# A change to a kernel

A Trainium2 kernel in raw Bass. Each change is traced through the code before it is run; then its result is given, and at the end why.

## The inputs

From the reference program:

~~~python
kernel_name = 'mk_vit_tower_cls_d2_tok_img768_r4_384d76'
~~~

The reference program's inputs, by name, type and shape:

~~~text
x: float32 [4, 3, 512, 192]
cls_tok: float32 [1, 1, 192]
L0_tok_freq_bands: float32 [6]
L0_tok_W: float32 [192, 6912]
L0_attn_norm1_w: float32 [192]
L0_attn_w_in: float32 [192, 780]
L0_attn_conv_w: float32 [384, 4]
L0_attn_w_bc: float32 [384, 96]
L0_attn_D_skip: float32 [6]
L0_attn_w_out: float32 [384, 192]
L0_attn_norm2_w: float32 [192]
L0_attn_ff_w1: float32 [192, 768]
L0_attn_ff_b1: float32 [768]
L0_attn_ff_w2: float32 [768, 192]
L0_attn_ff_b2: float32 [192]
L0_ffn_ln1_g: float32 [192]
L0_ffn_ln1_b: float32 [192]
L0_ffn_in_proj_w: float32 [576, 192]
L0_ffn_in_proj_b: float32 [576]
L0_ffn_out_proj_w: float32 [192, 192]
L0_ffn_out_proj_b: float32 [192]
L0_ffn_ln2_g: float32 [192]
L0_ffn_ln2_b: float32 [192]
L0_ffn_router_w: float32 [8, 192]
L0_ffn_router_b: float32 [8]
L0_ffn_w1: float32 [8, 192, 768]
L0_ffn_b1: float32 [8, 768]
L0_ffn_w2: float32 [8, 768, 192]
L0_ffn_b2: float32 [8, 192]
L1_attn_W: float32 [4, 192, 192]
L1_attn_b: float32 [4, 192]
L1_attn_bn_gamma: float32 [4, 192]
L1_attn_bn_beta: float32 [4, 192]
L1_attn_bn_mean: float32 [4, 192]
L1_attn_bn_var: float32 [4, 192]
L1_ffn_gumbel_weights: float32 [3]
L1_ffn_n1l_g: float32 [192]
L1_ffn_n1l_b: float32 [192]
L1_ffn_n1s_g: float32 [192]
L1_ffn_n1s_b: float32 [192]
L1_ffn_w_qkv: float32 [192, 576]
L1_ffn_w_proj: float32 [192, 192]
L1_ffn_b_proj: float32 [192]
L1_ffn_n2l_g: float32 [192]
L1_ffn_n2l_b: float32 [192]
L1_ffn_n2s_g: float32 [192]
L1_ffn_n2s_b: float32 [192]
L1_ffn_w_fc1: float32 [192, 768]
L1_ffn_b_fc1: float32 [768]
L1_ffn_w_fc2: float32 [768, 192]
L1_ffn_b_fc2: float32 [192]
~~~

## The kernel

This version passes the check below. Parts that the changes do not touch are left out, as marked.

~~~python
from contextlib import ExitStack
import numpy as np
import concourse.bass as bass
from concourse import mybir
ALU = mybir.AluOpType
ACT = mybir.ActivationFunctionType
F32 = mybir.dt.float32
F16 = mybir.dt.float16
X = mybir.AxisListType.X
BATCH, SEQ, D = 4, 512, 192
T = SEQ + 1
NT = BATCH * T
TT = 114
NTILE = NT // TT
CW = 3 * TT
NCH = NT // CW
DH = D // 2
NW = SEQ * 3 * D * BATCH // (BATCH * SEQ)
NB2 = 12
HEADS, HD = 12, 16
FF = 4 * D
NF = FF // 128
EXPERTS = 8
DIN, SH, ST, SP = 384, 6, 8, 64
L = 57
NC1 = T // L
# ... lines 27 to 32 stand in the diff
CONST = {}
def _constants():
    p = np.arange(128)
    parts = [("ident", np.eye(128))]
    row_h, row_z, row_n = p // 16, (p // 8) % 2, p % 8
    parts.append(("bd", (row_h[:, None] == (np.arange(DIN) // SP)[None]) & (p < 96)[:, None]))
    q = np.arange(96)
    swap = np.zeros((128, 96))
    swap[q, (q // 16) * 16 + (1 - (q // 8) % 2) * 8 + q % 8] = 1
    parts.append(("swap", swap))
# ... lines 43 to 47 left out
    parts.append(("rank", np.broadcast_to(EXPERTS - np.arange(EXPERTS), (128, EXPERTS))))
    at, cols = 0, []
    for name, a in parts:
        CONST[name] = (at, a.shape[1])
        at += a.shape[1]
        cols.append(np.asarray(a, np.float32))
    return np.ascontiguousarray(np.concatenate(cols, 1))
CONSTANTS = _constants()
class Own:
    def __init__(self, eng, sem):
        self.eng, self.sem, self.n = eng, sem, 0
    def did(self, ins):
        self.n += 1
        ins.then_inc(self.sem, 1)
        return ins
    def wait(self, but=0):
        if self.n > but:
            self.eng.wait_ge(self.sem, self.n - but)
class Core:
    def __init__(self, nc, ins):
        self.nc, self.ins, self.sems = nc, ins, []
        self.stored = nc.alloc_semaphore("out_stored")
        self.pair = [nc.alloc_psum_tensor(f"banks{2 * i}{2 * i + 1}", [128, 1024], F32) for i in range(4)]
        self.bank = [self.pair[i // 2][:, i % 2 * 512:(i % 2 + 1) * 512] for i in range(8)]
    def sem(self, name):
        self.sems.append(self.nc.alloc_semaphore(name))
        return self.sems[-1]
# ... lines 75 to 79 left out
    def sb(self, ctx, name, shape, dt=F32):
        return ctx.enter_context(self.nc.sbuf_tensor(name, shape, dt))
    def const(self, name, rows=128):
        at, n = CONST[name]
        return self.consts[0:rows, at:at + n]
def bc(ap, shape):
    return ap.broadcast_to(shape)
def load_shared(c, out_ctx):
# ... lines 88 to 90 left out
    c.hN = c.sb(out_ctx, "hN", [128, NTILE, D])
# ... lines 92 to 94 left out
        def _(sp):
            sp.dma_start(c.consts[:, :], c.ins["consts"]).then_inc(loaded, 16)
            sp.wait_ge(loaded, 16)
        @block.vector
        def _(dve):
            dve.memset(c.ones[:, :], 1.0).then_inc(ones_set, 1)
            dve.wait_ge(ones_set, 1)
def layer_buffers(c, ctx):
    c.xN = c.sb(ctx, "xN", [128, NTILE, D])
    c.xT = c.sb(ctx, "xT", [DH + 1, 2, NT])
    ones_row = c.sem("ones_row")
    with c.nc.Block() as block:
        @block.vector
        def _(dve):
            dve.memset(c.xT[DH:DH + 1, :, :], 1.0).then_inc(ones_row, 1)
# ... lines 110 to 121 stand in the diff
            w_in, raw_in, f_in = c.sem("tok_w_in"), c.sem("raw_in"), c.sem("freq_in")
            tp, ev = c.sem("tok_transposed"), [c.sem("tok_copied_v"), c.sem("tok_copied_s")]
            zero_set = c.sem("cls_columns_zeroed")
            jobs = []
            for i in range(BATCH):
                for k, (c0, n) in enumerate(CC):
                    jobs.append(("raw", i, k, n))
# ... lines 129 to 134 stand in the diff
                    for b in range(BATCH):
                        sp.dma_start(raw[:, b, :, :], c.ins["x"][b].rearrange("c n d -> (c n d)").rearrange(
# ... lines 137 to 156 stand in the diff
                            c0 = CC[a][0]
# ... lines 158 to 199 stand in the diff
                own = Own(dve, vown)
                own.did(dve.memset(halfpi[:, :], HALF_PI))
# ... lines 202 to 211 stand in the diff
                    own.did(dve.tensor_scalar(fm[0:m, :], fy[0:m, :], MAGIC, MAGIC, ALU.add, ALU.subtract))
                    own.wait()
                    if n >= 2:
                        dve.wait_ge(used, 2 * (n - 1))
                    own.did(dve.tensor_tensor(fr[0:m, s, :], fy[0:m, :], fm[0:m, :], ALU.subtract))
                    own.wait()
                    dve.scalar_tensor_tensor(fa[0:m, s, :], fr[0:m, s, :], -1.0, fr[0:m, s, :], ALU.mult, ALU.max).then_inc(rest, 1)
                    if n == per:
                        write_h(0)
# ... lines 221 to 247 stand in the diff
                                  start=True, stop=True).then_inc(accd, 1)
            @block.sync
            def _(sp):
                sp.wait_ge(out_v, 18)
                for b in range(BATCH):
                    t, r = divmod(b * T, TT)
                    sp.dma_start(c.hN[r:r + 1, t, :], c.ins["cls_tok"][0]).then_inc(cls_in, 16)
                sp.wait_ge(cls_in, 16 * BATCH)
def stats(dve, own, c, src, st, mv):
    for i in range(NTILE):
        own.did(dve.bn_stats(st[0:TT, i, :], src[0:TT, i, :]))
# ... lines 259 to 262 left out
class Split:
    def __init__(self, c, ctx, name):
        self.x = c.sb(ctx, name + "_x", [128, 2, NT])
        self.h = c.sb(ctx, name + "_halves", [128, 4, NT], F16)
# ... lines 267 to 269 left out
def norm(c, name, outer, kind, gains, biases=None, residual=False, split=None):
    nc = c.nc
    with ExitStack() as ctx:
# ... lines 273 to 281 left out
        tp, ev = c.sem(name + "_transposed"), [c.sem(name + "_cp_v"), c.sem(name + "_cp_s")]
        n_dma = len(gains or []) + len(biases or [])
        halves = len(gains) if gains else 1
        src = yN if kind else c.xN
# ... lines 286 to 295 left out
        high, low = c.sem(name + "_high"), [c.sem(name + "_low_v"), c.sem(name + "_low_p")]
        out = split.x if split else c.xT
        with nc.Block() as block:
            @block.sync
            def _(sp):
                for i, g in enumerate((gains or []) + (biases or [])):
                    at = i if i < halves else 2 + i - halves
                    for o in range(2):
                        for p0, c0, k in spans[o]:
                            sp.dma_start(gb[p0:p0 + k, at, o:o + 1], c.ins[g][c0:c0 + k].rearrange("(p a) -> p a", a=1),
                                         allow_slow_non_contiguous=True).then_inc(gb_in, 16)
                if n_dma:
                    sp.wait_ge(gb_in, 16 * n_dma)
            def copy_out(eng, par):
                if n_dma:
                    eng.wait_ge(gb_in, 16 * n_dma)
                for n in range(2 * NCH):
# ... lines 313 to 318 left out
                    eng.wait_ge(tp, n + 1)
                    dst, ps = out[0:rows, o, ch * CW:(ch + 1) * CW], c.bank[n % 8][0:rows, 0:CW]
# ... lines 321 to 335 left out
                    ins.then_inc(ev[par], 1)
                    if split and par == 1:
                        eng.wait_ge(ev[0], ch + 1)
                        eng.wait_ge(ev[1], ch + 1)
                        cols = slice(ch * CW, (ch + 1) * CW)
                        eng.copy(split.h[:, 0:2, cols], split.x[:, :, cols]).then_inc(high, 1)
            def low_part(eng, ch, o):
                eng.wait_ge(high, ch + 1)
                cols, r = slice(ch * CW, (ch + 1) * CW), (128, 64)[o]
                eng.tensor_tensor(split.h[0:r, 2 + o, cols], split.x[0:r, o, cols], split.h[0:r, o, cols],
                                  ALU.subtract).then_inc(low[o], 1)
            @block.gpsimd
            def _(pool):
                if split:
                    for ch in range(NCH):
                        low_part(pool, ch, 1)
            @block.vector
            def _(dve):
                own = Own(dve, own_s)
                done = 0
                def rstd(e):
                    nonlocal done
                    dve.tensor_scalar(ve[0:TT, :], var, e, None, ALU.add).then_inc(var_ready, 1)
# ... lines 359 to 369 left out
                if outer and kind is None:
                    for i in range(NTILE):
                        dve.tensor_scalar(c.xN[0:TT, i, :], c.hN[0:TT, i, :], mv[0:TT, i, 0:1],
                                          rs[0:TT, i:i + 1], ALU.subtract, ALU.mult).then_inc(y_ready, 1)
                elif outer:
# ... lines 375 to 385 left out
                    for i in range(NTILE):
                        dve.tensor_scalar(yN[0:TT, i, :], c.hN[0:TT, i, :], mv[0:TT, i, 0:1],
                                          rs[0:TT, i:i + 1], ALU.subtract, ALU.mult).then_inc(y_ready, 1)
# ... lines 389 to 409 left out
            def _(act):
# ... lines 411 to 413 left out
                if both:
                    act.wait_ge(shift_ready, 1)
                    for i in range(NTILE):
                        act.activation(c.xN[0:TT, i, :], c.hN[0:TT, i, :], ACT.Identity, bias=sc[0:TT, 1, i:i + 1],
                                       scale=sc[0:TT, 0, i:i + 1]).then_inc(x_ready, 1)
                copy_out(act, 1)
            @block.tensor
            def _(pe):
                for n in range(2 * NCH):
                    ch, o = divmod(n, 2)
                    if n >= 8:
                        pe.wait_ge(ev[n % 2], (n - 8) // 2 + 1)
                    pe.wait_ge(y_ready, 3 * ch + 3)
                    for i in range(3):
                        for p0, c0, k in spans[o]:
                            ps = c.bank[n % 8][p0:p0 + k, i * TT:(i + 1) * TT]
                            y, idn = src[0:TT, 3 * ch + i, c0:c0 + k], c.const("ident", TT)[:, 0:TT]
# ... lines 431 to 454 left out
def to_tokens(c, name, loads, terms, row, into=None, spike=None):
# ... lines 456 to 459 left out
    with nc.Block() as block:
        @block.sync
        def _(sp):
            for dst, src in loads:
                sp.dma_start(dst, src).then_inc(w_in, 16)
        @block.gpsimd
        def _(pool):
            if row is not None:
                for i in range(NTILE):
                    pool.tensor_tensor(into[0:TT, i, :], into[0:TT, i, :], row(i), ALU.add).then_inc(biased, 1)
        @block.tensor
        def _(pe):
            if loads:
                pe.wait_ge(w_in, 16 * len(loads))
            for i in range(NTILE):
                if i >= 8:
                    pe.wait_ge(added, i - 7)
                ps = c.bank[i % 8][0:TT, 0:D]
# ... lines 478 to 481 left out
        def _(dve):
            for i in range(NTILE):
# ... lines 484 to 486 left out
                ps, x = c.bank[i % 8][0:TT, 0:D], into[0:TT, i, :]
# ... lines 488 to 492 left out
def mixer_project(c, sg, vT, coef):
# ... lines 494 to 496 left out
    with ExitStack() as ctx:
# ... lines 498 to 500 left out
        par = c.sb(ctx, "params", [128, NBC * SH, 2])
# ... lines 502 to 504 left out
        proj, ev = c.sem("mix_projected"), [c.sem("mix_v_copied"), c.sem("mix_gate_done")]
# ... lines 506 to 508 left out
        jobs = [(g, m, b, s) for b in range(BATCH) for s in range(3) for m in range(3) for g in (1, 0)]
        with nc.Block() as block:
            @block.sync
            def _(sp):
                sp.dma_start(w[:, :, :], c.ins["L0_attn_w_in"].rearrange("(o p) n -> p o n", p=DH)).then_inc(w_in, 16)
                sp.dma_start(cw[:, :, :], c.ins["L0_attn_conv_w"].rearrange("(k p) t -> p k t", p=128)
                             ).then_inc(cw_in, 16)
# ... lines 516 to 605 left out
def mixer_responses(c, ctx, coef, gs, ab, zx, de):
# ... lines 607 to 617 left out
    tp, ev, rest_ev = c.sem("G_transposed"), [c.sem("G_copied_v"), c.sem("G_copied_s")], c.sem("resp_copied")
    P = LANES
    jobs = [(q, t0) for t0 in range(0, L, 4) for q in range(2)]
    with nc.Block() as block:
        def copy_out(eng, copy, par):
            for n, (q, t0) in enumerate(jobs):
                if par is not None and n % 2 != par:
                    continue
                k = min(4, L - t0)
                eng.wait_ge(tp, n + 1)
                copy(gs[0:L, t0:t0 + k, q * P:(q + 1) * P],
                     c.bank[n % 6][0:L, 0:k * P].rearrange("p (a b) -> p a b", a=k)).then_inc(ev[0 if par is None else par], 1)
# ... lines 630 to 673 left out
        def _(act):
            copy_out(act, act.copy, 1)
        @block.tensor
        def _(pe):
            idn = c.const("ident", P)[:, 0:P]
# ... lines 679 to 702 left out
def mixer_bc(c, ctx, vT, gs, ab, zx, acT, bw):
# ... lines 704 to 712 left out
    tp, ev = c.sem("bc_transposed"), [c.sem("bc_copied_v"), c.sem("bc_copied_s")]
    per = [min(5, NBC - 5 * i) for i in range(8)]
    jobs = [(kind, i) for kind in range(3) for i in range(0, NBC, 8)]
    with nc.Block() as block:
        @block.sync
        def _(sp):
            sp.dma_start(w[:, :, :], c.ins["L0_attn_w_bc"].rearrange("(k p) n -> p k n", p=128)).then_inc(w_in, 16)
        @block.tensor
        def _(pe):
# ... lines 722 to 729 left out
            for n, (kind, i) in enumerate(jobs):
# ... lines 731 to 734 left out
                for j in range(i, i + k):
                    src = (bcn[0:L, kind, j * SH:(j + 1) * SH, :].rearrange("p a b -> p (a b)") if kind < 2 else
# ... lines 737 to 740 left out
        def copy_out(eng, copy, par):
            for n, (kind, i) in enumerate(jobs):
                if n % 2 != par:
                    continue
                k = min(8, NBC - i)
                rows = 48 if kind < 2 else 96
                eng.wait_ge(tp, n + 1)
                dst = c.xT[0:48, kind, i * L:(i + k) * L] if kind < 2 else acT[:, i * L:(i + k) * L]
                copy(dst, c.bank[n % 8][0:rows, 0:k * L]).then_inc(ev[par], 1)
        @block.scalar
        def _(act):
            for i in range(8):
                act.wait_ge(done, i + 1)
                n = per[i] * 96
                act.activation(ac[0:L].rearrange("p a b c -> p (a b c)")[:, i * 480:i * 480 + n],
                               c.bank[i][0:L, 0:n], ACT.Square).then_inc(sq, 1)
            act.wait_ge(sm, 1)
            act.activation(sr[0:L, :], ss[0:L, :], ACT.Sqrt).then_inc(rt, 1)
            copy_out(act, act.copy, 1)
        @block.vector
        def _(dve):
# ... lines 762 to 765 left out
            dve.tensor_scalar(ss[0:L, :], ss[0:L, :], 1e-12, None, ALU.add).then_inc(sm, 1)
# ... lines 767 to 769 left out
            for i in range(8):
                k = per[i] * SH
                dve.tensor_tensor(bcn[0:L, :, i * 30:i * 30 + k, :].rearrange("p z g n -> p g z n"),
                                  c.bank[i][0:L, 0:k * 2 * ST].rearrange("p (g z n) -> p g z n", z=2, n=ST),
                                  ss[0:L, i * 60:i * 60 + 2 * k].rearrange("p (g z) -> p g z", z=2).unsqueeze(3)
                                  .broadcast_to((L, k, 2, ST)), ALU.mult).then_inc(nd, 1)
            dve.wait_ge(nd, 8)
            for z in range(2):
                dve.tensor_tensor(ac[0:L, :, z, :], bcn[0:L, 1, :, :],
                                  ab[0:L, z, :].unsqueeze(2).broadcast_to((L, NG, ST)), ALU.mult).then_inc(nd, 1)
# ... lines 780 to 783 left out
def mixer_chain(c, ctx, sg, vT, gs, acT, bw, de):
# ... lines 785 to 797 left out
    steps = [(ch, b, b * NC1 + ch) for ch in range(NC1) for b in range(BATCH)]
    last = N - BATCH
    with nc.Block() as block:
        @block.sync
        def _(sp):
            for e in range(2):
                for k in range(3):
                    h = 2 * k + e
                    sp.dma_start(dsk[64 * e:64 * e + 64, k:k + 1], c.ins["L0_attn_D_skip"][h:h + 1].rearrange(
                        "(a n) -> a n", a=1).broadcast_to((64, 1))).then_inc(d_in, 16)
        @block.gpsimd
        def _(pool):
            for n, (ch, b, bc_) in enumerate(steps):
                if n >= 2:
                    pool.wait_ge(cb_done, n - 1)
                pool.tensor_tensor(cbd[:, n % 2, :, :],
                                   c.xT[0:48, 1, bc_ * L:(bc_ + 1) * L].unsqueeze(1).broadcast_to((48, SH, L)),
                                   c.const("h48", 48).unsqueeze(2).broadcast_to((48, SH, L)),
                                   ALU.mult).then_inc(cbd_ready, 1)
        @block.scalar
        def _(act):
            for n in range(N):
                act.wait_ge(u_t, n + 1)
                if n >= 2:
                    act.wait_ge(y_done, n - 1)
                    act.wait_ge(s_done, min(n - 1, last))
                act.copy(u[0:L, n % 2, :], c.bank[n % 2][0:L, 0:DIN]).then_inc(u_ready, 1)
# ... lines 825 to 869 left out
        def _(dve):
            own = Own(dve, own_s)
            def prepare(n):
                ch, b, bc_ = steps[n]
                if n < last:
                    if n >= 2:
                        dve.wait_ge(s_done, n - 1)
                    own.did(dve.tensor_scalar(tm[:, n % 2, :], c.const("ident", 96)[:, 0:96],
                                              de[:, 0, bc_:bc_ + 1], None, ALU.mult))
                    own.wait()
                    dve.scalar_tensor_tensor(tm[:, n % 2, :], c.const("swap", 96), de[:, 1, bc_:bc_ + 1],
                                             tm[:, n % 2, :], ALU.mult, ALU.add).then_inc(tm_ready, 1)
# ... lines 882 to 890 left out
            for n, (ch, b, bc_) in enumerate(steps):
                if n + 1 < N:
                    prepare(n + 1)
                if n < last:
# ... lines 895 to 897 left out
                    dve.tensor_tensor(state[:, b, ch % 2, :], c.bank[6 + n % 2][0:96, 0:DIN], c.const("bd", 96),
                                      ALU.mult).then_inc(s_ready, 1)
                dve.wait_ge(y_done, n + 1)
                for k in range(3):
                    dve.scalar_tensor_tensor(yd[:, n % 2, k, :], vT[:, k, bc_ * L:(bc_ + 1) * L], dsk[:, k:k + 1],
                                             c.bank[4 + n % 2][:, k * L:(k + 1) * L], ALU.mult, ALU.add
# ... lines 904 to 907 left out
def mlps(c, name, x, variants, func):
    nc = c.nc
    with ExitStack() as ctx:
        w1f = c.sb(ctx, name + "_w1_in", [128, 2, FF])
        w2f = c.sb(ctx, name + "_w2_in", [128, NF, D])
        w1 = c.sb(ctx, name + "_w1", [128, 2, 3, FF], F16)
        w2 = c.sb(ctx, name + "_w2", [128, 2, NF, 2, D], F16)
        b1 = c.sb(ctx, name + "_b1", [128, 2, NF])
        b2 = c.sb(ctx, name + "_b2", [128, 2, D])
        hid = c.sb(ctx, name + "_hidden", [128, 2, NF, CW])
        hh = c.sb(ctx, name + "_hidden_halves", [128, 2, 2, NF, CW], F16)
        part = c.sb(ctx, name + "_sum", [128, 2, D])
        w1_in, w2_in = c.sem(name + "_w1_loaded"), c.sem(name + "_w2_loaded")
        b_in = [c.sem(name + "_b_in0"), c.sem(name + "_b_in1")]
        w_high, w_split = c.sem(name + "_w_high"), c.sem(name + "_w_split")
        up, act_done, high, low, down, own_s, added = (
            c.sem(name + q) for q in ("_up", "_act", "_high", "_low", "_down", "_part_own", "_added"))
        jobs = [(v, ch) for v, va in enumerate(variants) for ch in va["chunks"]]
        first, final = {}, {}
        for n, (v, ch) in enumerate(jobs):
            first.setdefault(v, n)
            final[v] = n
        F2 = NF // 2
        with nc.Block() as block:
            @block.sync
            def _(sp):
                for v, va in enumerate(variants):
                    s = v % 2
                    if v:
                        sp.wait_ge(w_split, 3 * v)
                    w = va["w1"]
                    sp.dma_start(w1f[:, 0, :], w[0:128, :]).then_inc(w1_in, 16)
                    for p in (0, 64):
                        sp.dma_start(w1f[p:p + 64, 1, :], w[128:D, :]).then_inc(w1_in, 16)
                    sp.dma_start(w2f[:, :, :], va["w2"].rearrange("(f p) n -> p f n", p=128)).then_inc(w2_in, 16)
                    if v >= 2:
                        sp.wait_ge(act_done, NF * (final[v - 2] + 1))
                        sp.wait_ge(added, 3 * (final[v - 2] + 1))
                    sp.dma_start(b1[:, s, :], va["b1"].rearrange("(f p) -> p f", p=128),
# ... lines 947 to 953 stand in the diff
                        (w1[64:128, s, 1, :], w1f[64:128, 1, :], w1[64:128, s, 1, :], 1),
                        (w2[:, s, :, 1, :], w2f[:, :, :], w2[:, s, :, 0, :], 2)]
                if hi_eng is not None:
                    if v >= 2:
# ... lines 958 to 974 stand in the diff
                    v, ch = jobs[n]
                    s, terms = v % 2, variants[v]["terms"]
                    if n == first[v]:
                        pe.wait_ge(w_split, 3 * (v + 1))
                    for f in range(NF):
                        m = n * NF + f
                        if m >= 4:
                            pe.wait_ge(act_done, m - 3)
                        for k, (ws, xs, rows) in enumerate(terms):
# ... lines 984 to 988 left out
                for n, (v, ch) in enumerate(jobs):
                    if n + 1 < len(jobs):
                        up_proj(n + 1)
                    s, cols = v % 2, variants[v]["n"]
                    pe.wait_ge(low, F2 * (n + 1))
                    for i in range(3):
# ... lines 995 to 997 left out
                        ps = c.bank[4 + m % 4][0:TT, 0:2 * cols].rearrange("p (z n) -> p z n", z=2)
                        t = slice(i * TT, (i + 1) * TT)
                        for f in range(NF):
                            def high_products():
                                return pe.matmul(ps, hh[:, n % 2, 0, f, t], w2[:, s, f, :, 0:cols],
                                                 start=(f == 0), stop=(f == NF - 1), skip_group_check=True)
                            if f == 0:
                                high_products()
                            pe.matmul(ps[:, 0, :], hh[:, n % 2, 1, f, t], w2[:, s, f, 0, 0:cols],
                                      start=False, stop=False, skip_group_check=True)
                            if f:
                                ins = high_products()
# ... lines 1010 to 1016 stand in the diff
                    if n >= 2:
                        act.wait_ge(low, F2 * (n - 1))
                        act.wait_ge(down, 3 * (n - 1))
                    for f in range(NF):
# ... lines 1021 to 1027 stand in the diff
            @block.vector
            def _(dve):
                own = Own(dve, own_s)
                split_weights(0, None, None, dve)
                def low_parts(n):
                    for f in range(0, NF, 2):
                        dve.wait_ge(high, F2 * n + f // 2 + 1)
                        if n >= 2 and f == 0:
                            dve.wait_ge(down, 3 * (n - 1))
                        dve.tensor_tensor(hh[:, n % 2, 1, f:f + 2, :], hid[:, n % 2, f:f + 2, :],
                                          hh[:, n % 2, 0, f:f + 2, :], ALU.subtract).then_inc(low, 1)
                low_parts(0)
                for n, (v, ch) in enumerate(jobs):
                    if n + 1 < len(jobs):
                        low_parts(n + 1)
                    cols, gain = variants[v]["n"], variants[v]["gain"]
                    if n == first[v]:
                        dve.wait_ge(b_in[v % 2], 32 * (v // 2 + 1))
                    for i in range(3):
# ... lines 1047 to 1055 stand in the diff
                        if gain is None:
                            ins = dve.tensor_tensor(y, q, y, ALU.add)
                        else:
                            ins = dve.scalar_tensor_tensor(y, q, gain(t), y, ALU.mult, ALU.add)
                        ins.then_inc(added, 1)
def qkv(c, name, source, bias, q2, kT, v):
    nc = c.nc
    E2 = 64
    with ExitStack() as ctx:
        w = c.sb(ctx, name + "_w", [DH + 1, 2, 3 * D])
        wrow = c.sb(ctx, name + "_rows", [DH, 6, D]) if bias is not None else None
        parts = c.sb(ctx, name + "_parts", [128, 2, 2, HEADS, E2], F16)
        idh = c.sb(ctx, name + "_ident", [128, 128], F16)
        names = ("_w_in", "_b_in", "_set", "_w_turned", "_placed", "_proj", "_proj_v", "_high", "_low", "_again",
                 "_turned", "_k_out", "_q_out", "_v_out")
        (w_in, b_in, init, wt, placed, pqk, pv, high, low, again, turned, k_out, q_out, v_out) = (
# ... lines 1072 to 1074 left out
        def cols(n):
# ... lines 1076 to 1079 left out
        with nc.Block() as block:
            @block.sync
            def _(sp):
                if bias is None:
                    sp.dma_start(w[0:DH, :, :], source.rearrange("(o p) n -> p o n", p=DH)).then_inc(w_in, 16)
                else:
                    sp.dma_start(wrow[:, :, :], source.rearrange("(a p) n -> p a n", p=DH)).then_inc(w_in, 16)
                    sp.dma_start(w[DH:DH + 1, 1, :], bias.rearrange("(a n) -> a n", a=1)).then_inc(b_in, 16)
            @block.gpsimd
            def _(pool):
                pool.memset(parts[:, :, 0, :, :], 0.0).then_inc(init, 1)
                pool.memset(parts[:, :, 1, :, :], 0.0).then_inc(init, 1)
                pool.tensor_copy(idh[:, :], c.const("ident")).then_inc(init, 1)
# ... lines 1093 to 1095 left out
                for n in range(N):
                    m = cols(n)[1]
                    pool.wait_ge(high, n + 1)
# ... lines 1099 to 1102 left out
            def _(pe):
# ... lines 1104 to 1115 left out
                def project(n):
                    at, m = cols(n)
                    if n >= 2:
                        pe.wait_ge(low, 2 * (n - 1))
# ... lines 1120 to 1132 left out
                for n in range(N):
# ... lines 1134 to 1136 left out
                    pe.wait_ge(low, 2 * n + 2)
# ... lines 1138 to 1151 left out
            def _(act):
                act.wait_ge(init, 5)
                for n in range(N + 1):
                    if n < N:
# ... lines 1156 to 1160 left out
                        act.copy(parts[0:m, n % 2, :, :, 0:HD],
                                 c.bank[n % 2][0:m, 0:2 * D].rearrange("p (z h e) -> p z h e", z=2, e=HD)
                                 ).then_inc(high, 1)
# ... lines 1164 to 1173 left out
            def _(dve):
# ... lines 1175 to 1182 left out
                for n in range(N + 1):
                    if n < N:
                        at, m = cols(n)
                        dve.wait_ge(high, n + 1)
                        ps = c.bank[n % 2][0:m, 0:2 * D].rearrange("p (z h e) -> p z h e", z=2, e=HD)
                        for z, to in ((0, 16), (1, 33)):
                            dve.tensor_tensor(parts[0:m, n % 2, z, :, to:to + HD], ps[:, z, :, :],
                                              parts[0:m, n % 2, z, :, 0:HD], ALU.subtract).then_inc(low, 1)
# ... lines 1191 to 1197 left out
def attention(c, name, q2, kT, v, aT):
    nc = c.nc
    NK = len(KT)
    HALF = T // 2 + 1
    START = (0, T - HALF)
    scale = HD ** -0.5
    groups = [(b, j) for b in range(BATCH) for j in range(3)]
    G = len(groups)
    with ExitStack() as ctx:
# ... lines 1207 to 1240 left out
        with nc.Block() as block:
            @block.gpsimd
            def _(pool):
                pool.tensor_copy(idh[:, :], c.const("ident")).then_inc(init, 1)
                pool.memset(mexp[:, :, :, :, :], 0.0).then_inc(init, 1)
                pool.memset(mx[:, :, :, :, :], 0.0).then_inc(init, 1)
            @block.tensor
            def _(pe):
                pe.wait_ge(init, 3)
                def ring_unit(at):
                    kind, g, i = ring[at]
# ... lines 1252 to 1383 left out
def heads_out(c, name, aT, weights):
    nc = c.nc
    with ExitStack() as ctx:
# ... lines 1387 to 1391 left out
        with nc.Block() as block:
            @block.gpsimd
            def _(pool):
                pool.memset(oT[DH:DH + 1, :, :, :], 1.0).then_inc(ones, 1)
# ... lines 1396 to 1427 left out
            def _(act):
                for i in range(NTILE):
                    act.wait_ge(turned, i + 1)
                    if i >= 2:
                        act.wait_ge(done, i - 1)
                    act.copy(oT[0:DH, i % 2, :, :], c.bank[3 + i % 2][0:DH, 0:2 * TT].rearrange("p (k t) -> p k t", k=2)
                             ).then_inc(channels, 1)
            @block.vector
            def _(dve):
                def add(i):
# ... lines 1438 to 1440 left out
                for i in range(NTILE):
                    dve.wait_ge(tokens, i + 1)
                    ps = c.bank[i % 3][0:TT, 0:3 * 128].rearrange("p (h e) -> p h e", e=2 * HD)
# ... lines 1444 to 1458 left out
    w_in, b_in, tp, placed = (c.sem("outp_w" + x) for x in ("_in", "_bias_in", "_turned", "_placed"))
    with nc.Block() as block:
        @block.sync
        def _(sp):
            sp.dma_start(row[:, :, :], c.ins["L0_ffn_out_proj_w"].rearrange("(a p) n -> p a n", p=DH)
                         ).then_inc(w_in, 16)
            sp.dma_start(w[DH:DH + 1, 1, :], c.ins["L0_ffn_out_proj_b"].rearrange("(a n) -> a n", a=1)
                         ).then_inc(b_in, 16)
            sp.wait_ge(b_in, 16)
        @block.vector
        def _(dve):
            for o in range(2):
                dve.wait_ge(tp, o + 1)
                dve.tensor_copy(w[0:DH, o, :], c.bank[o][0:DH, 0:D]).then_inc(placed, 1)
        @block.tensor
        def _(pe):
            pe.wait_ge(w_in, 16)
            for o in range(2):
                for a in range(2):
                    ins = pe.transpose(c.bank[o][0:DH, a * DH:(a + 1) * DH], row[:, a, o * DH:(o + 1) * DH],
                                       c.const("ident", DH)[:, 0:DH])
                ins.then_inc(tp, 1)
    heads_out(c, "outp", aT, lambda i: w)
def route(c, x, comb):
    nc = c.nc
    E = EXPERTS
    with ExitStack() as ctx:
# ... lines 1486 to 1493 left out
        w_in, tp, placed, done = c.sem("router_in"), c.sem("router_turned"), c.sem("router_placed"), c.sem("logits")
        own_s, shifted, exped = c.sem("route_own"), c.sem("logits_shifted"), c.sem("router_exp")
        with nc.Block() as block:
            @block.sync
            def _(sp):
                sp.dma_start(row[:, :], c.ins["L0_ffn_router_w"]).then_inc(w_in, 16)
                sp.dma_start(rb[:, :], c.ins["L0_ffn_router_b"].rearrange("(a n) -> a n", a=1)).then_inc(w_in, 16)
# ... lines 1501 to 1515 left out
            def _(act):
                act.wait_ge(shifted, 1)
                act.activation(pr[0:TT, :, :], lg[0:TT, :, :], ACT.Exp).then_inc(exped, 1)
            @block.vector
            def _(dve):
# ... lines 1521 to 1529 left out
                P, L_, R, TOP = pr[0:TT], lg[0:TT], tie[0:TT], top[0:TT]
# ... lines 1531 to 1575 left out
        wT = c.sb(ctx, "sp_wT", [DH + 1, 4, 2, D])
# ... lines 1577 to 1601 left out
                def _(act):
                    act.wait_ge(var_r, 2)
                    act.activation(pc[:, 2, :, :], pc[:, 1, :, :], ACT.Sqrt).then_inc(sq_r, 1)
                    act.activation(pr[:, 5, :], pr[:, 4, :], ACT.Sqrt).then_inc(sq_r, 1)
# ... lines 1606 to 1632 left out
                def _(pe):
                    pe.wait_ge(scaled, 8)
                    for n in range(8):
                        w, o = divmod(n, 2)
                        for a in range(2):
                            ins = pe.transpose(c.bank[n][0:DH, a * DH:(a + 1) * DH], wr[:, w, a, o * DH:(o + 1) * DH],
                                               c.const("ident", DH)[:, 0:DH])
                        ins.then_inc(tp, 1)
# ... lines 1641 to 1644 left out
        jobs = kjobs + qjobs + cjobs + xjobs
# ... lines 1646 to 1677 left out
            def _(pool):
                pool.memset(x3[DH:DH + 1, :, :], 1.0).then_inc(x3_ones, 1)
# ... lines 1680 to 1705 left out
        def _(sp):
            sp.dma_start(w[0:DH, 0, :, :], c.ins["L1_ffn_w_proj"].rearrange("(k p) n -> p k n", p=DH)
                         ).then_inc(w_in, 16)
            sp.dma_start(w[DH:DH + 1, 0, 1, :], c.ins["L1_ffn_b_proj"].rearrange("(a n) -> a n", a=1)
                         ).then_inc(w_in, 16)
# ... lines 1711 to 1739 left out
        def _(dve):
            for k in range(3):
                s = slice(6 * k, 6 * k + 6)
                dve.tensor_tensor(c.hN[0:TT, s, :], c.hN[0:TT, s, :], c.xN[0:TT, s, :], ALU.add).then_inc(summed, 1)
        @block.sync
        def _(sp):
            view = out.rearrange("b t d -> (b t) d").rearrange("(i p) d -> p i d", p=TT)
            for k in range(3):
                s = slice(6 * k, 6 * k + 6)
                sp.wait_ge(summed, k + 1)
                sp.dma_start(view[:, s, :], c.hN[0:TT, s, :]).then_inc(stored, 16)
            sp.wait_ge(stored, 48)
# ... lines 1752 to 1757 left out
        def _(sp):
            sp.dma_start(g[:, :], c.ins["L1_ffn_gumbel_weights"].rearrange("(a n) -> a n", a=1).broadcast_to((128, 3))
                         ).then_inc(g_in, 16)
            sp.wait_ge(g_in, 16)
# ... lines 1762 to 1808 left out
    arrays, ins = {}, {}
# ... lines 1810 to 1812 left out
        ins[name] = nc.dram_tensor(f"in_{name}_dram", a.shape, _mybir.dt.from_np(a.dtype), kind="ExternalInput").ap()
# ... lines 1814 to 1817 left out
~~~

## The check

Each version is built for the chip and then run in the instruction-level simulator with its race detector on. The run must end, and the outputs must be finite and agree with the reference within bounds. A version can fail by a data race, a semaphore race, a deadlock, NaN or inf, wrong values, a read of memory that it has not written, or a refusal by the build. The simulator fills memory that was never written with NaN and refuses most reads of bytes that still belong to an earlier tile.

## Change 1, to the kernel above

~~~diff
--- before.py
+++ after.py
@@ -27,6 +27,7 @@
 NBC = NT // L
 LANES = NBC * SH // 2
 KT = [(k * TT, min(TT, T - k * TT)) for k in range((T + TT - 1) // TT)]
+W_SCALE = 64.0
 MAGIC = 12582912.0
 TWO_PI = 6.283185
 HALF_PI = 1.5707963
@@ -110,12 +111,13 @@
 def tok_features(c):
     nc = c.nc
     NCC = 5
+    REST = NW % 128
     CC = [(k * 128, min(128, NW - k * 128)) for k in range(NCC)]
     HALF = NT // 2
     with ExitStack() as ctx:
-        wT = c.sb(ctx, "tok_wT", [128, NCC, NB2, D])
+        wT = c.sb(ctx, "tok_wT", [128, 2, NCC, NB2, D], F16)
         rT = c.sb(ctx, "raw_T", [128, NCC, NT])
-        freq = c.sb(ctx, "freq", [128, 6])
+        freq = c.sb(ctx, "freq", [128, 9])
         with ExitStack() as early:
             w = c.sb(early, "tok_w", [DH, 2, NW * NB2])
             raw = c.sb(early, "raw", [128, 4, 4, NW])
@@ -129,6 +131,11 @@
             for k, (c0, n) in enumerate(CC):
                 for f in range(0, NB2, 2):
                     jobs.append(("w", k, f, n))
+            kind_of = [job[0] for job in jobs]
+            def read_out(n):
+                if kind_of[n] == "w":
+                    return ev[0], 2 * kind_of[:n + 1].count("w")
+                return ev[1], kind_of[:n + 1].count("raw")
             with nc.Block() as block:
                 @block.sync
                 def _(sp):
@@ -137,20 +144,29 @@
                             "(i p w) -> p i w", p=128, w=NW)).then_inc(raw_in, 16)
                     for o in range(2):
                         sp.dma_start(w[:, o, :], c.ins["L0_tok_W"][o * DH:(o + 1) * DH, :]).then_inc(w_in, 16)
-                    sp.dma_start(freq[:, :], c.ins["L0_tok_freq_bands"].rearrange(
-                        "(a n) -> a n", a=1).broadcast_to((128, 6))).then_inc(f_in, 16)
-                    sp.wait_ge(f_in, 16)
+                    bands = c.ins["L0_tok_freq_bands"].rearrange("(a n) -> a n", a=1)
+                    sp.dma_start(freq[:, 0:6], bands.broadcast_to((128, 6))).then_inc(f_in, 16)
+                    for e in range(2):
+                        sp.dma_start(freq[e * REST:(e + 1) * REST, 6:9],
+                                     c.ins["L0_tok_freq_bands"].rearrange("(n e) -> e n", e=2)[e:e + 1, :]
+                                     .broadcast_to((REST, 3)), allow_slow_non_contiguous=True).then_inc(f_in, 16)
+                    sp.wait_ge(f_in, 48)
                 @block.tensor
                 def _(pe):
                     pe.wait_ge(raw_in, 16 * BATCH)
+                    idn = c.const("ident")
                     for n, (kind, a, k, m) in enumerate(jobs):
                         if n >= 8:
-                            pe.wait_ge(ev[n % 2], (n - 8) // 2 + 1)
+                            pe.wait_ge(*read_out(n - 8))
+                        bank = c.bank[n % 8]
                         if kind == "raw":
+                            c0 = CC[k][0]
                             for i in range(4):
-                                c0 = CC[k][0]
-                                ins = pe.transpose(c.bank[n % 8][0:m, i * 128:(i + 1) * 128],
-                                                   raw[:, a, i, c0:c0 + m], c.const("ident"))
+                                src = raw[:, a, i, c0:c0 + m]
+                                ins = pe.transpose(bank[0:m, i * 128:(i + 1) * 128], src, idn)
+                                if m < 128:
+                                    ins = pe.matmul(bank[m:2 * m, i * 128:(i + 1) * 128], src, idn,
+                                                    start=True, stop=True)
                         else:
                             if n == BATCH * NCC:
                                 pe.wait_ge(w_in, 32)
@@ -158,42 +174,55 @@
                             for f in range(2):
                                 for o in range(2):
                                     s = c0 * NB2 + k + f
-                                    ins = pe.transpose(
-                                        c.bank[n % 8][0:m, (f * 2 + o) * DH:(f * 2 + o + 1) * DH],
-                                        w[:, o, s:s + (m - 1) * NB2 + 1:NB2], c.const("ident", DH)[:, 0:DH])
+                                    src = w[:, o, s:s + (m - 1) * NB2 + 1:NB2]
+                                    idw = c.const("ident", DH)[:, 0:DH]
+                                    if m == 128:
+                                        ins = pe.transpose(bank[:, (f * 2 + o) * DH:(f * 2 + o + 1) * DH], src, idw)
+                                    elif f == 0:
+                                        ins = pe.transpose(bank[0:m, o * DH:(o + 1) * DH], src, idw)
+                                    else:
+                                        ins = pe.matmul(bank[m:2 * m, o * DH:(o + 1) * DH], src, idw,
+                                                        start=True, stop=True)
                         ins.then_inc(tp, 1)
-                def copy_out(eng, copy, par):
-                    for n, (kind, a, k, m) in enumerate(jobs):
-                        if n % 2 != par:
-                            continue
-                        eng.wait_ge(tp, n + 1)
-                        if kind == "raw":
-                            dst = rT[0:m, k, a * T + 1:(a + 1) * T]
-                            src = c.bank[n % 8][0:m, :]
-                        else:
-                            dst = wT[0:m, a, k:k + 2, :].rearrange("p f d -> p (f d)")
-                            src = c.bank[n % 8][0:m, 0:2 * D]
-                        copy(dst, src).then_inc(ev[par], 1)
                 @block.vector
                 def _(dve):
                     for b in range(BATCH):
                         dve.memset(rT[:, :, b * T:b * T + 1], 0.0).then_inc(zero_set, 1)
-                    copy_out(dve, dve.tensor_copy, 0)
+                    count = 0
+                    for n, (kind, a, f, m) in enumerate(jobs):
+                        if kind == "raw":
+                            continue
+                        dve.wait_ge(tp, n + 1)
+                        k = 2 if m == 128 else 1
+                        src = c.bank[n % 8][:, 0:k * D]
+                        high, low = (wT[:, z, a, f:f + k, :].rearrange("p f d -> p (f d)") for z in range(2))
+                        dve.tensor_scalar(high, src, W_SCALE, None, ALU.mult).then_inc(ev[0], 1)
+                        count += 1
+                        dve.wait_ge(ev[0], count)
+                        dve.scalar_tensor_tensor(low, src, W_SCALE, high, ALU.mult, ALU.subtract).then_inc(ev[0], 1)
+                        count += 1
                 @block.scalar
                 def _(act):
-                    copy_out(act, act.copy, 1)
+                    for n, (kind, b, k, m) in enumerate(jobs):
+                        if kind == "w":
+                            continue
+                        act.wait_ge(tp, n + 1)
+                        act.copy(rT[:, k, b * T + 1:(b + 1) * T], c.bank[n % 8][:, :]).then_inc(ev[1], 1)
         fy = c.sb(ctx, "angle", [128, HALF])
         fm = c.sb(ctx, "angle_rounded", [128, HALF])
         fr = c.sb(ctx, "angle_rest", [128, 2, HALF])
         fa = c.sb(ctx, "angle_abs", [128, 2, HALF])
         feat = c.sb(ctx, "features", [128, 2, 2, HALF])
+        fh = c.sb(ctx, "feature_halves", [128, 2, 2, 2, HALF], F16)
         halfpi = c.sb(ctx, "half_pi", [128, 1])
         vown = c.sem("tok_v_own")
         rest, used = c.sem("angle_ready"), c.sem("angle_used")
-        fready, fused = c.sem("features_ready"), c.sem("features_used")
+        fhigh, flow, fused = c.sem("features_high"), c.sem("features_low"), c.sem("features_used")
         accd, out_v, cls_in = c.sem("tok_accumulated"), c.sem("tok_h_written"), c.sem("cls_in")
-        steps = [(hf, k, f) for hf in range(2) for k in range(NCC) for f in range(6)]
-        per = NCC * 6
+        steps = [(hf, k, f, wf) for hf in range(2)
+                 for k, f, wf in [(k, f, f) for k in range(NCC - 1) for f in range(6)]
+                 + [(NCC - 1, 6 + p, 2 * p) for p in range(3)]]
+        per = len(steps) // 2
         with nc.Block() as block:
             @block.vector
             def _(dve):
@@ -202,10 +231,10 @@
                 def write_h(hf):
                     dve.wait_ge(accd, hf + 1)
                     for t in range(9):
-                        dve.tensor_copy(c.hN[0:TT, hf * 9 + t, :],
-                                        c.bank[t // 2][0:TT, (t % 2) * D:(t % 2 + 1) * D]).then_inc(out_v, 1)
-                for n, (hf, k, f) in enumerate(steps):
-                    m, s = CC[k][1], n % 2
+                        dve.tensor_scalar(c.hN[0:TT, hf * 9 + t, :], c.bank[t // 2][0:TT, (t % 2) * D:(t % 2 + 1) * D],
+                                          1.0 / W_SCALE, None, ALU.mult).then_inc(out_v, 1)
+                for n, (hf, k, f, wf) in enumerate(steps):
+                    m, s = 128, n % 2
                     src = rT[0:m, k, hf * HALF:(hf + 1) * HALF]
                     own.did(dve.tensor_scalar(fy[0:m, :], src, freq[0:m, f:f + 1], None, ALU.mult))
                     own.wait()
@@ -221,27 +250,45 @@
                 write_h(1)
             @block.scalar
             def _(act):
-                for n, (hf, k, f) in enumerate(steps):
-                    m, s = CC[k][1], n % 2
+                def high_parts(n):
+                    s = n % 2
+                    act.wait_ge(used, 2 * n + 2)
+                    if n >= 2:
+                        act.wait_ge(fused, n - 1)
+                    act.copy(fh[:, s, :, 0, :], feat[:, s, :, :]).then_inc(fhigh, 1)
+                for n in range(len(steps)):
+                    s = n % 2
                     act.wait_ge(rest, n + 1)
                     if n >= 2:
-                        act.wait_ge(fused, n - 1)
-                    act.activation(feat[0:m, s, 0, :], fr[0:m, s, :], ACT.Sin, scale=TWO_PI).then_inc(used, 1)
-                    act.activation(feat[0:m, s, 1, :], fa[0:m, s, :], ACT.Sin, bias=halfpi[0:m, :],
+                        act.wait_ge(flow, 2 * (n - 1))
+                    act.activation(feat[:, s, 0, :], fr[:, s, :], ACT.Sin, scale=TWO_PI).then_inc(used, 1)
+                    act.activation(feat[:, s, 1, :], fa[:, s, :], ACT.Sin, bias=halfpi[:, :],
                                    scale=-TWO_PI).then_inc(used, 1)
+                    high_parts(n)
+            @block.gpsimd
+            def _(pool):
+                for n in range(len(steps)):
+                    s = n % 2
+                    pool.wait_ge(fhigh, n + 1)
+                    for q in range(2):
+                        pool.scalar_tensor_tensor(fh[:, s, q, 1, :], fh[:, s, q, 0, :], -1.0, feat[:, s, q, :],
+                                                  ALU.mult, ALU.add).then_inc(flow, 1)
             @block.tensor
             def _(pe):
-                for n, (hf, k, f) in enumerate(steps):
-                    m, s = CC[k][1], n % 2
-                    pe.wait_ge(used, 2 * n + 2)
+                for n, (hf, k, f, wf) in enumerate(steps):
+                    s = n % 2
+                    pe.wait_ge(fhigh, n + 1)
                     if n == per:
                         pe.wait_ge(out_v, 9)
-                    for q in range(2):
-                        for t in range(9):
-                            ins = pe.matmul(c.bank[t // 2][0:TT, (t % 2) * D:(t % 2 + 1) * D],
-                                            feat[0:m, s, q, t * TT:(t + 1) * TT], wT[0:m, k, 6 * q + f, :],
-                                            start=(n % per == 0 and q == 0 and t % 2 == 0),
-                                            stop=(n % per == per - 1 and q == 1), skip_group_check=True)
+                    for z, y in ((0, 0), (0, 1), (1, 0)):
+                        if z:
+                            pe.wait_ge(flow, 2 * n + 2)
+                        for q in range(2):
+                            for t in range(9):
+                                ins = pe.matmul(c.bank[t // 2][0:TT, (t % 2) * D:(t % 2 + 1) * D],
+                                                fh[:, s, q, z, t * TT:(t + 1) * TT], wT[:, y, k, 6 * q + wf, :],
+                                                start=(n % per == 0 and q == z == y == 0 and t % 2 == 0),
+                                                stop=(n % per == per - 1 and q == z == 1), skip_group_check=True)
                     ins.then_inc(fused, 1)
                     if n % per == per - 1:
                         pe.matmul(c.bank[7][0:1, 0:1], c.ones[0:1, 0:1], c.ones[0:1, 0:1],
@@ -947,7 +994,7 @@
                                  allow_slow_non_contiguous=True).then_inc(b_in[s], 16)
                     sp.dma_start(b2[:, s, :], va["b2"].rearrange("(a n) -> a n", a=1).broadcast_to((128, D))
                                  ).then_inc(b_in[s], 16)
-            def split_weights(v, hi_eng, copy, lo_eng):
+            def split_weights(v, hi_eng, scale, lo_eng):
                 s = v % 2
                 highs = [(w1[:, s, 0:2, :], w1f[:, :, :], w1_in, 48), (w2[:, s, :, 0, :], w2f[:, :, :], w2_in, 16)]
                 lows = [(w1[:, s, 2, :], w1f[:, 0, :], w1[:, s, 0, :], 1),
@@ -958,17 +1005,17 @@
                         hi_eng.wait_ge(down, 3 * (final[v - 2] + 1))
                     for dst, src, loaded, per in highs:
                         hi_eng.wait_ge(loaded, per * (v + 1))
-                        copy(dst, src).then_inc(w_high, 1)
+                        scale(dst, src).then_inc(w_high, 1)
                 if lo_eng is not None:
                     for k, (dst, a, b, need) in enumerate(lows):
                         lo_eng.wait_ge(w_high, 2 * v + need)
                         if k:
                             lo_eng.wait_ge(w_split, 3 * v + k)
-                        lo_eng.tensor_tensor(dst, a, b, ALU.subtract).then_inc(w_split, 1)
+                        lo_eng.scalar_tensor_tensor(dst, a, W_SCALE, b, ALU.mult, ALU.subtract).then_inc(w_split, 1)
             @block.gpsimd
             def _(pool):
                 for v in range(1, len(variants)):
-                    split_weights(v, pool, pool.tensor_copy, pool)
+                    split_weights(v, pool, lambda dst, src: pool.tensor_scalar(dst, src, W_SCALE, None, ALU.mult), pool)
             @block.tensor
             def _(pe):
                 def up_proj(n):
@@ -1010,7 +1057,7 @@
                         ins.then_inc(down, 1)
             @block.scalar
             def _(act):
-                split_weights(0, act, act.copy, None)
+                split_weights(0, act, lambda dst, src: act.activation(dst, src, ACT.Copy, scale=W_SCALE), None)
                 for n, (v, ch) in enumerate(jobs):
                     if n == first[v]:
                         act.wait_ge(b_in[v % 2], 32 * (v // 2 + 1))
@@ -1021,7 +1068,7 @@
                         m = n * NF + f
                         act.wait_ge(up, m + 1)
                         act.activation(hid[:, n % 2, f, :], c.bank[m % 4][:, 0:CW], func,
-                                       bias=b1[:, v % 2, f:f + 1]).then_inc(act_done, 1)
+                                       bias=b1[:, v % 2, f:f + 1], scale=1.0 / W_SCALE).then_inc(act_done, 1)
                         if f % 2:
                             act.wait_ge(act_done, m + 1)
                             act.copy(hh[:, n % 2, 0, f - 1:f + 1, :], hid[:, n % 2, f - 1:f + 1, :]).then_inc(high, 1)
@@ -1047,9 +1094,11 @@
                         m, t = 3 * n + i, 3 * ch + i
                         dve.wait_ge(down, m + 1)
                         ps, y, q = c.bank[4 + m % 4][0:TT], c.xN[0:TT, t, 0:cols], part[0:TT, m % 2, 0:cols]
-                        own.did(dve.tensor_tensor(q, ps[:, 0:cols], b2[0:TT, v % 2, 0:cols], ALU.add))
+                        own.did(dve.scalar_tensor_tensor(q, ps[:, 0:cols], 1.0 / W_SCALE, b2[0:TT, v % 2, 0:cols],
+                                                         ALU.mult, ALU.add))
                         own.wait()
-                        own.did(dve.tensor_tensor(q, ps[:, cols:2 * cols], q, ALU.add))
+                        own.did(dve.scalar_tensor_tensor(q, ps[:, cols:2 * cols], 1.0 / W_SCALE, q,
+                                                         ALU.mult, ALU.add))
                         own.wait()
                         if m >= 3:
                             dve.wait_ge(added, m - 2)
~~~

### Trace

1. Hunks in order.
   - Constants: `W_SCALE = 64.0`.
   - Token buffers: `REST`; `wT` becomes F16 with a high/low axis; `freq` gets 9 columns.
   - `read_out(n)` replaces the parity waits on `ev`.
   - `freq` comes from three DMAs on `f_in`. PE fills rows 64-127 of the last chunk with matmuls. DVE takes all "w" jobs, ACT all "raw" jobs.
   - New buffer `fh`; semaphores `fhigh`, `flow`; `steps` becomes 4-tuples.
   - `write_h` multiplies by 1/64; rows are always 128.
   - ACT makes high parts, Pool low parts, and PE runs three passes over banks 0-4.
   - `mlps`: weights scaled by 64 in `split_weights`; 1/64 in the activation and in both `part` updates.

2. Sizes. NW = 576, so CC is four chunks of 128 and one of 64. REST = 64 and 2*REST = 128. T = 513, NT = 2052, HALF = 1026. `wT` takes 2*5*12*192*2 = 46080 bytes per partition, the same as 5*12*192*4 before. The early phase grows only by 12 bytes of `freq`. The later buffers take 4104+4104+8208+8208+16416+16416 = 57456 bytes, and `halfpi` 4 more, under the 55296+36864 = 92160 of `w` and `raw`, which belong to the `early` stack closed before them. Space closes.

3. Frequencies. Columns 0:6 get all rows. For e = 0, rows 0-63 of columns 6:9 get bands 0,2,4; for e = 1, rows 64-127 get bands 1,3,5. Source and destination are both [64,3], and the strided source carries the slow flag. The writes are disjoint; three DMAs give 48 and `sp.wait_ge(f_in, 48)` asks for the full total, so no partial count is trusted.

4. PE, raw jobs n = 0..19. For k = 4, is every row that ACT reads written? `pe.transpose(bank[0:m, ...])` covers rows 0-63. `pe.matmul(bank[m:2 * m, ...], src, idn, start=True, stop=True)` has lhsT [128,64] and rhs [128,128], giving [64,128] on rows 64-127. Output start 64 is a legal column tile. `start` clears bits only in quadrants 2 and 3 by the Trainium skill's PSUM page, and nothing accumulates in either half. ACT then reads `c.bank[n % 8][:, :]`, all written. The `tp` increment sits on the last matmul, and the TensorE page states that matmuls complete in program order, so it covers the transposes as well.

5. PE, w jobs n = 20..49. For m = 128, four transposes fill columns 0:384. For m = 64, f = 0 fills rows 0-63 of columns 0:192 and f = 1 fills rows 64-127 of them, with K = 96 and output [64,96]. DVE reads `[:, 0:k * D]` with k = 1, so 192 columns, all written. The last chunk stores feature f in the lower rows and f+1 in the upper ones, at slots 0,2,...,10 of `wT`.

6. Bank reuse. n = 8 waits ev[1] >= 1; n = 20 (bank 4) looks at job 12 and waits ev[1] >= 13; n = 27 waits ev[1] >= 20; n = 28 waits ev[0] >= 2; n = 49 looks at job 41, the 22nd w job, and waits ev[0] >= 44. DVE increments ev[0] twice per job, the second time on the last read of the bank, and ACT alone increments ev[1]. Could ev[0] reach 2 before the low part has read the bank? The next high part follows it on the strict FIFO of DVE, and before each low part `dve.wait_ge(ev[0], count)` demands every earlier increment. DVE starts with n = 20 and needs nothing of ACT; PE gets past the raw jobs on ACT alone. No cycle.

7. DVE operands. `tensor_scalar(high, src, W_SCALE, ...)` reads PSUM and writes F16 in SBUF. `scalar_tensor_tensor(low, src, W_SCALE, high, ALU.mult, ALU.subtract)` has one PSUM tensor and one SBUF tensor, within the limit of one PSUM input. The value is 64*W - high. The wait before it covers the same-engine read of `high`. Legal and ordered.

8. Steps. per = 4*6 + 3 = 27, 54 in all. Last chunk: f = 6+p, wf = 2p; slots 6*q+wf are 0,2,4 for q = 0 and 6,8,10 for q = 1, exactly those written in step 5. Rows 64-127 use band 2p+1, slot row feature 6q+2p+1 and the duplicated raw values, which pairs correctly. The class columns are zeroed over all 128 rows and all chunks by the memsets.

9. Slots of `feat` and `fh`. At n = 0, ACT waits rest 1, writes both sines, waits used 2, copies the high part and posts fhigh 1. Pool waits 1, writes two low parts, flow = 2. At n = 2, ACT waits flow 2 before overwriting `feat[:,0]`, so Pool has finished both reads; it waits fused 1 before overwriting `fh[:,0,:,0]`. Does Pool's write of `fh[:,0,q,1]` follow PE's read of step 0? fhigh 3 is posted only after fused >= 1, so yes. At n = 53 the waits are flow 104, used 108, fused 52; all are reached.

10. PE waits fhigh n+1 before z = 0, and flow 2n+2 before z = 1. `q == z == y == 0` holds only in the first pass with q = 0, so each even t clears its bank and the odd t overwrites on cleared bits. The stop falls in pass (1,0), q = 1, the last. `fused` is on the last matmul of all three passes. Omitting low*low loses only tiny terms.

11. Turn of halves. DVE at n = 27 posts rest 28, then `write_h(0)` waits accd 1, which PE posts after step 26; that needs only rest up to 27. PE step 27 waits out_v 9, so DVE's reads of banks 0-4 precede the clearing. ACT step 28 waits for rest 29, after `write_h`. No cycle; 18 increments satisfy the cls DMA. The 1/64 cancels the weight scale.

12. `fr` and `fa`: `dve.wait_ge(used, 2 * (n - 1))` still precedes their rewriting, and the copies to `fh` read only `feat`. The wait removed from PE on `used` is subsumed by fhigh, which follows used 2n+2.

13. Pool operands. `pool.scalar_tensor_tensor(fh..., -1.0, feat..., ALU.mult, ALU.add)` touches SBUF only, starts every operand at partition 0, and yields feat - high. Whether Pool takes this instruction form the Trainium skill does not say; the lines printed before the change give only `tensor_tensor`, `memset` and `tensor_copy` on Pool. It remains a build risk, without a line showing refusal. The Pool form in `mlps` shares it. There Pool's in-place low part of `w1[64:128, s, 1]` keeps its `w_high` and `w_split` waits.

14. `mlps` values. Highs are 64*w on ACT (Copy computes scale*in) or Pool; lows are 64*a - b. The up product is 64 times the plain one, and `func(scale*in + bias)` with 1/64 leaves `b1` unscaled. Down: q = ps/64 + b2, then q = ps'/64 + q; both column halves come from scaled `w2`. Each DVE form has one PSUM input, and `own.wait()` stays between them. F16 overflow would need a weight above about 1000, while the scaling lifts low parts away from the subnormals.

15. Weighing. Banks, counts, layouts and scales all close. The riskiest new access is the three-stage slot reuse of `feat` and `fh`, closed by `act.wait_ge(flow, 2 * (n - 1))` and `act.wait_ge(fused, n - 1)`. The one open point is the builder's acceptance of the Pool instruction. The forecast is a pass.

Verdict before the run: it passes the check (chance of passing: 86 in 100).

### Result

The version was refused by the build.

~~~text
ValueError: I-1362: Engine Pool is invalid for TensorScalarPtr instruction. Must be DVE. A scalar_tensor_tensor runs only on the Vector engine (DVE), and the compiler refuses the program. Use nc.vector.scalar_tensor_tensor
  line 1864, in kernel: tower(nc, ins, out)
  line 1820, in tower: tok_features(c)
  line 268, in tok_features: @block.gpsimd
  line 274, in _: pool.scalar_tensor_tensor(fh[:, s, q, 1, :], fh[:, s, q, 0, :], -1.0, feat[:, s, q, :],
~~~

## Trying a fix

Step 13 named this risk. The message's line 274, reached through lines 268 and 1820, is `pool.scalar_tensor_tensor(fh...)`; I-1362 rejects Pool because only DVE runs that form. The `mlps` low parts repeat it for v >= 1. Pool needs `tensor_tensor`, with weights scaled beforehand.

~~~diff
--- before.py
+++ after.py
@@ -272,6 +272,6 @@
                     pool.wait_ge(fhigh, n + 1)
                     for q in range(2):
-                        pool.scalar_tensor_tensor(fh[:, s, q, 1, :], fh[:, s, q, 0, :], -1.0, feat[:, s, q, :],
-                                                  ALU.mult, ALU.add).then_inc(flow, 1)
+                        pool.tensor_tensor(fh[:, s, q, 1, :], feat[:, s, q, :], fh[:, s, q, 0, :],
+                                           ALU.subtract).then_inc(flow, 1)
             @block.tensor
             def _(pe):
@@ -995,5 +995,5 @@
                     sp.dma_start(b2[:, s, :], va["b2"].rearrange("(a n) -> a n", a=1).broadcast_to((128, D))
                                  ).then_inc(b_in[s], 16)
-            def split_weights(v, hi_eng, scale, lo_eng):
+            def split_weights(v, hi_eng, scale, copy, lo_eng):
                 s = v % 2
                 highs = [(w1[:, s, 0:2, :], w1f[:, :, :], w1_in, 48), (w2[:, s, :, 0, :], w2f[:, :, :], w2_in, 16)]
@@ -1004,17 +1004,20 @@
                     if v >= 2:
                         hi_eng.wait_ge(down, 3 * (final[v - 2] + 1))
-                    for dst, src, loaded, per in highs:
+                    for k, (dst, src, loaded, per) in enumerate(highs):
                         hi_eng.wait_ge(loaded, per * (v + 1))
-                        scale(dst, src).then_inc(w_high, 1)
+                        scale(src, src).then_inc(w_high, 1)
+                        hi_eng.wait_ge(w_high, 4 * v + 2 * k + 1)
+                        copy(dst, src).then_inc(w_high, 1)
                 if lo_eng is not None:
                     for k, (dst, a, b, need) in enumerate(lows):
-                        lo_eng.wait_ge(w_high, 2 * v + need)
+                        lo_eng.wait_ge(w_high, 4 * v + 2 * need)
                         if k:
                             lo_eng.wait_ge(w_split, 3 * v + k)
-                        lo_eng.scalar_tensor_tensor(dst, a, W_SCALE, b, ALU.mult, ALU.subtract).then_inc(w_split, 1)
+                        lo_eng.tensor_tensor(dst, a, b, ALU.subtract).then_inc(w_split, 1)
             @block.gpsimd
             def _(pool):
                 for v in range(1, len(variants)):
-                    split_weights(v, pool, lambda dst, src: pool.tensor_scalar(dst, src, W_SCALE, None, ALU.mult), pool)
+                    split_weights(v, pool, lambda dst, src: pool.tensor_scalar(dst, src, W_SCALE, None, ALU.mult),
+                                  pool.tensor_copy, pool)
             @block.tensor
             def _(pe):
@@ -1058,5 +1061,5 @@
             @block.scalar
             def _(act):
-                split_weights(0, act, lambda dst, src: act.activation(dst, src, ACT.Copy, scale=W_SCALE), None)
+                split_weights(0, act, lambda dst, src: act.activation(dst, src, ACT.Copy, scale=W_SCALE), act.copy, None)
                 for n, (v, ch) in enumerate(jobs):
                     if n == first[v]:
@@ -1076,5 +1079,5 @@
             def _(dve):
                 own = Own(dve, own_s)
-                split_weights(0, None, None, dve)
+                split_weights(0, None, None, None, dve)
                 def low_parts(n):
                     for f in range(0, NF, 2):
~~~

Both Pool uses become `tensor_tensor` subtractions, a form that `low_part` already runs on Pool with F32 and F16 inputs. The weights are scaled in place, then copied; `w_high` now rises by four per variant and the waits match. Reloads still wait for `w_split`, after all readers. No buffer or semaphore is added. The remaining risks are Pool's `tensor_scalar`, not yet reached by the build, and anything the refusal hid in the simulator. Chance of passing: 84 in 100.

The patched version passed the check.

The run confirms that the build takes the subtraction on Pool and that the recounted `w_high` waits hold; the patched version was not run on a chip. The patch cures the fault for the check and keeps the split on Pool. It gives up the single scale-and-cast of the high parts and also DVE's fused low part for v = 0, which was legal. No run tested the `mlps` hunks alone. The calls of `mlps` stand in left-out lines, so the printed text does not show how many variants there are, nor whether Pool's `tensor_scalar` and its waits for v >= 1 were reached by the run that passed.

## Why change 1 failed

The deciding rule comes from the build's message: `scalar_tensor_tensor` belongs to the Vector engine, whatever the operands. Before the change, the low parts of the `mlps` weights used `lo_eng.tensor_tensor(dst, a, b, ALU.subtract)`, a form that the printed Pool code already used elsewhere, and `tok_features` had no Pool block. The refusal ended the build before `mlps`, so the second use was never reported by itself.

On a chip. The build refuses this version, so no program exists and nothing reaches a chip.

The trace in hindsight. Step 13 met the deciding line. It noted that the Pool code printed before the change shows only `tensor_tensor`, `memset` and `tensor_copy`, and then counted the new form as a small build risk. The likely assumption was that a form DVE accepts, with SBUF operands from partition 0, is accepted by Pool too. In the printed kernel before the change every `scalar_tensor_tensor` is issued by `dve`, while Pool subtracts or adds through `tensor_tensor`; that contrast was a warning, though not a proof.

Step 13 did see that the Pool form in `mlps` shares the risk, but beyond that it checked only its waits. Step 15 then named the slot reuse of `feat` and `fh` as the riskiest access and forecast a pass with the Pool question still open.

Step 9 is right that "fhigh 3 is posted only after fused >= 1": `act.wait_ge(fused, n - 1)` in `high_parts` asks for exactly that at n = 2. The patched version keeps that wait and the counts of `flow`, and it passed. The counts of steps 5, 6, 8 and 10 agree with the code as well.

To carry over. When a change moves arithmetic onto Pool, or swaps the instruction inside a helper whose engine is a parameter, check for every engine passed in that it accepts that instruction form: `scalar_tensor_tensor` is accepted on DVE only, while a plain `tensor_tensor` subtraction passes on Pool.
